# A change to a kernel

A Trainium2 kernel in raw Bass for eight cores. Each change is traced through the code before it is run; then its result is given, and at the end why.

## The inputs

The reference program's inputs, by name, type and shape, before any split over the cores:

~~~text
L0_attn_x: float32 [2, 4096, 2048]
L0_attn_w_dq: float32 [2048, 128]
L0_attn_gamma_q: float32 [128]
L0_attn_w_uq: float32 [128, 2048]
L0_attn_w_dkv: float32 [2048, 192]
L0_attn_gamma_kv: float32 [128]
L0_attn_w_ukv: float32 [128, 1280]
L0_attn_w_o: float32 [4096, 2048]
L0_ffn_w_up: float32 [4096, 2048]
L0_ffn_w_down: float32 [2048, 4096]
~~~

## The kernel

This version passes the check below. Parts that the changes do not touch are left out, as marked.

~~~python
import contextlib
import numpy as np
import ml_dtypes
import concourse.bass as bass
import concourse.mybir as mybir
from concourse.bass_utils import run_bass_kernel_spmd
F32 = mybir.dt.float32
BF16 = mybir.dt.bfloat16
FP16 = mybir.dt.float16
I32 = mybir.dt.int32
I16 = mybir.dt.int16
AF = mybir.ActivationFunctionType
# ... lines 13 to 16 left out
H, NKV = 16, 4
# ... lines 18 to 23 left out
P = 128
NCH = 8
OWN = 8
# ... lines 27 to 30 left out
    def __init__(self, at=None):
        self.known = at
        self.at = {}
# ... lines 34 to 44 left out
def ap3(tensor, off, dims, row=0):
    return bass.AP(tensor, off + row * dims[0][0], dims)
# ... lines 47 to 50 left out
def attention_pairs():
    pairs = []
    for i in range(OWN):
        for g in range(NKV):
# ... lines 55 to 57 left out
            for kt in range(0, 4 * i, 2):
                runs.append(([(kt, 0, 0, 512), (kt + 1, 0, 512, 512)], False))
# ... lines 60 to 94 left out
def _write(c):
# ... lines 96 to 116 left out
    def sem(name):
        return top.enter_context(nc.semaphore(name))
    with top:
# ... lines 120 to 122 left out
            end[0] += nbytes
            return end[0] - nbytes
        def at(name, cols, dtype, off, rows=P):
            return nc.alloc_sbuf_tensor_at(name, [rows, cols], dtype, offset=off)
        R_W = region(65536)
        R_Q = region(32768)
        R_Y = region(32768)
        R_R = region(24576)
        R_K = region(32768)
        R_I = region(16384)
        R_S = region(4096)
        Q4 = [at(f"q4_{i}", D, BF16, R_Q + 4096 * i) for i in range(OWN)]
        ring = [at(f"ring{i}", D, F32, R_R + 8192 * i) for i in range(3)]
        ring += [at(f"ring{i + 3}", D, F32, R_Y + 8192 * i) for i in range(2)]
        ring += [at("ring5", D, F32, R_I)]
        ringi = [r.bitcast(I32) for r in ring]
        Kf = at("kf", NCH * D, BF16, R_K)
        zt = at("zt", S, BF16, R_Y + 16384)
        E = [at(f"e{i}", 1024, BF16, R_Y + 24576 + 2048 * i) for i in range(3)]
        wuvb = at("wuvb", 8 * CKV, BF16, R_Y + 24576 + 6144)
        o_ = R_W
        xT = [at(f"xT{i}", D, BF16, o_ + 4096 * i) for i in range(6)]
        wdkvb = at("wdkvb", 16 * 192, BF16, o_ + 24576)
        wdqb = at("wdqb", D, BF16, o_ + 30720)
        wuqb = at("wuqb", D, BF16, o_ + 34816)
# ... lines 148 to 157 stand in the diff
        cqT = at("cqT", P, BF16, o_ + 57088)
        wukb = at("wukb", 256, BF16, o_ + 57344)
        bsA = at("bsA", 60, F32, o_ + 58880)
        mvA = at("mvA", 20, F32, o_ + 59136)
        gw0 = at("gw0", 8, F32, o_ + 59456)
        xo = [at(f"xo{i}", 512, BF16, o_ + 59808 + 1024 * i) for i in range(4)]
        wdqf = at("wdqf", D, F32, R_K + 8192)
        wdkvf = at("wdkvf", 16 * 192, F32, R_K + 16384)
        ksq = at("ksq", D, BF16, R_I)
        qsq = at("qsq", D, BF16, R_I + 4096)
        wuqf = at("wuqf", D, F32, R_I + 8192)
        wuvf = at("wuvf", 8 * CKV, F32, R_W)
        Wp = [at(f"wp{h}", D, BF16, R_W + 4096 * h) for h in range(H)]
        wob = [at(f"wob{i}", D, BF16, R_I + 4096 * ((i + 2) % 4)) for i in range(4)]
        Ob = [at(f"ob{i}", 512, BF16, R_S + 1024 * i) for i in range(2)]
        dg = [at(f"dg{i}", 512, BF16, R_S + 2048 + 1024 * i) for i in range(2)]
        ObE = [at(f"obe{i}", 512, BF16, R_W + 59808 + 1024 * i) for i in range(4)]
        dgE = at("dge", 512, BF16, R_W + 55296)
        def ob_of(n):
            return ObE[n] if n < 4 else Ob[n % 2]
        def dg_of(n):
            return dgE if n < 4 else dg[n % 2]
        hT = at("hT", 32 * 1024, BF16, R_W)
        hTi = at("hTi", 32 * 1024, I16, R_W)
        hmx = at("hmx", 1024, F32, R_I + 8192)
# ... lines 183 to 209 left out
        supv, rsupv, sdnv, rsdnv = small("supv", 1), small("rsupv", 1), small("sdnv", 1), small("rsdnv", 1)
        sq1, sq127, srow2 = small("sq1", OWN), small("sq127", OWN), small("srow2", OWN)
        dn1536 = small("dn1536", 1)
        sc = small("sc", 48)
# ... lines 214 to 219 left out
        ps = top.enter_context(nc.psum_tensor("ps", [P, 4096], F32))
        psb = ps.bitcast(BF16)
        psh = ps.bitcast(FP16)
        def bank(b):
            return ps[:, b * 512:(b + 1) * 512]
# ... lines 225 to 238 left out
        pe2, dve2, act2, pool2 = sem("pe_att"), sem("dve_att"), sem("act_att"), sem("pool_att")
# ... lines 240 to 242 left out
        FEW, EARLY = 5, 8
# ... lines 244 to 268 left out
        def consumed(e, item):
# ... lines 270 to 272 left out
            elif kind == "wo":
                e.wait_ge(pool2, c("pool2", "wo", k))
            elif kind == "ws" and k < 48:
                e.wait_ge(dve2, c("dve2", "ws", k))
            elif kind == "ws":
# ... lines 278 to 282 left out
        with nc.Block() as blk:
            @blk.sync
            def _(s):
# ... lines 286 to 295 left out
                for item in STREAM[:N5]:
# ... lines 297 to 300 left out
                    elif item == ("x", 4):
# ... lines 302 to 328 left out
            def _(p):
# ... lines 330 to 339 left out
                def ksquare(r):
# ... lines 341 to 344 left out
                    p.tensor_tensor(ksq[:], k_, k_, op=ALU.mult).then_inc(pool1, 1)
                    c.up("pool1", "ksq", r)
                def qsquare(r):
                    p.wait_ge(act1, c("act1", "qc", r))
                    p.wait_ge(dve1, c("dve1", "qT", r))
                    p.wait_ge(pe1, c("pe1", "qn", r - 1))
                    p.tensor_tensor(qsq[:], Q4[r][:], Q4[r][:], op=ALU.mult).then_inc(pool1, 1)
                    c.up("pool1", "qsq", r)
# ... lines 353 to 358 left out
                p.tensor_tensor(w3, w3, ap3(constf, 2, [[NCF, P], [0, 8], [1, P]]), op=ALU.mult).then_inc(pool1, 1)
# ... lines 360 to 367 left out
                qsquare(6)
                ksquare(7)
                qsquare(7)
                for n in range(32):
# ... lines 372 to 374 left out
                    elif n == 2:
# ... lines 376 to 378 left out
                def clip(n):
                    if n >= 8:
                        p.wait_ge(pe4_, c("pe", "w", n - 8))
                    elif n == 4:
# ... lines 383 to 397 left out
            def _(e):
                def main(r, k):
                    at0 = (r % 2) * 1024
# ... lines 401 to 407 left out
                    for q_ in range(4):
                        dc = 4 * k + q_
                        for j in range(4):
                            if j == 2:
                                e.matmul(ps[:, at0 + 384:at0 + 512],
                                         xo[n % 4][:, q_ * P:(q_ + 1) * P],
                                         wdqb[:, dc * P:(dc + 1) * P], start=False, stop=dc == 15)
                            o_ = at0 + (j // 2) * 512 + (j % 2) * 192
                            i = e.matmul(ps[:, o_:o_ + 192], xT[n % 6][:, q_ * 512 + j * P:q_ * 512 + (j + 1) * P],
# ... lines 417 to 420 left out
                def turn(r):
# ... lines 422 to 428 left out
                    o_ = 2 * ((r % 2) * 1024 + 896)
                    e.transpose(psb[:, o_:o_ + P], cqb[:], iden)
                    for j in range(4):
                        i = e.transpose(psb[64:128, 4 * 1024 + 512 + j * P:4 * 1024 + 512 + (j + 1) * P],
                                        krb[:, j * 64:(j + 1) * 64], iden)
# ... lines 434 to 456 left out
                def qturn(r):
                    e.wait_ge(dve1, c("dve1", "qrope", r))
                    e.wait_ge(act1, c("act1", "uq", r, 2))
                    for h in range(H):
# ... lines 461 to 463 left out
                def knorm(r):
                    e.wait_ge(dve1, c("dve1", "qrope", r))
# ... lines 466 to 471 left out
                def qnorm(r):
# ... lines 473 to 475 left out
                    elif r == 6:
                        e.wait_ge(act1, c("act1", "uq", 7, 0))
                    else:
                        e.wait_ge(dve2, c("dve2", "ot", 3))
# ... lines 480 to 506 left out
                def scores(k):
                    p_ = PAIRS[k]
                    i_, g = p_.n // 4, p_.n % 4
                    at0 = 1536 if k < EARLY and k % 2 else k % 2 * 1024
                    if k >= 2:
                        e.wait_ge(act2, c("act2", "exp", k - 2))
                    elif k == 1:
# ... lines 514 to 516 left out
                    if k == EARLY + 1:
                        e.wait_ge(dve2, c("dve2", "o", 3))
                    for kt, j, o_, w in p_.tiles:
                        ko = (kt // 4) * D + g * 512 + (kt % 4) * P
# ... lines 521 to 524 left out
                        i = e.matmul(ps[:, at0 + o_:at0 + o_ + w], Kf[:, ko:ko + P], rhs, start=True, stop=not p_.diag)
                        if p_.diag:
                            i = e.matmul(ap3(ps, at0 + o_, [[4096, P], [w // 4, 4], [1, 32]]), iden,
# ... lines 528 to 530 left out
                def values(k):
                    p_ = PAIRS[k]
                    e.wait_ge(act2, c("act2", "exp", k))
                    if p_.first and p_.n >= 6:
                        e.wait_ge(dve2, c("dve2", "o", p_.n - 2))
                    elif p_.first and p_.n == 5:
                        e.wait_ge(dve1, c("dve1", "qT", 7))
                    elif p_.first and p_.n == 4:
                        e.wait_ge(dve1, c("dve1", "qred", 6))
                    elif p_.first and p_.n >= 1:
                        e.wait_ge(dve2, c("dve2", "o", p_.n - 1))
                    elif p_.first:
                        e.wait_ge(pool1, c("pool1", "z"))
                    ob = slot_bank(p_.n) * 512
                    for a, (kt, j, o_, w) in enumerate(p_.tiles):
                        dst = ap3(ps, ob + 32 * j, [[4096, P], [P, 4], [1, P - 32 * j]]) if j else ps[:, ob:ob + 512]
                        i = e.matmul(dst, zt[:, kt * P:(kt + 1) * P], E[k % 3][:, o_:o_ + w],
# ... lines 548 to 550 left out
                def unit(u):
# ... lines 552 to 554 left out
                    if u:
                        e.wait_ge(dve2, c("dve2", "wp", u - 1))
# ... lines 557 to 564 left out
                def sums(n):
                    e.wait_ge(dve2, c("dve2", "o", n))
                    if n == 4:
                        e.wait_ge(dve1, c("dve1", "kred", 7))
                    elif n:
                        e.wait_ge(dve2, c("dve2", "ot", n - 1))
                    else:
                        e.wait_ge(act1, c("act1", "qc", 7))
                    for b in range(4):
                        i = e.matmul(bank(norm_bank(n))[:, b:b + 1], ob_of(n)[0:1, b * P:(b + 1) * P], onesb[0:1, 0:1],
                                     start=True, stop=True)
                    i.then_inc(pe2, 1)
                    c.up("pe2", "l", n)
                def spread(n):
                    e.wait_ge(dve2, c("dve2", "dg", n))
                    e.matmul(bank(norm_bank(n)), onesb[:], dg_of(n)[:], start=True, stop=True).then_inc(pe2, 1)
                    c.up("pe2", "bc", n)
# ... lines 582 to 595 left out
                values(2)
                scores(4)
                qturn(7)
                values(3)
                scores(5)
                values(4)
                knorm(7)
                scores(6)
                values(5)
                qnorm(6)
                scores(7)
                values(6)
                scores(8)
                values(7)
                scores(9)
                NP_ = len(PAIRS)
                for k in range(EARLY, NP_ + 5):
                    if k < NP_:
                        e.wait_ge(act2, c("act2", "exp", k))
                    if k + 2 < NP_:
                        scores(k + 2)
                    if k == 20:
                        qnorm(7)
                    elif k == 25:
                        bound(1)
# ... lines 621 to 629 stand in the diff
                    if t:
                        e.wait_ge(dve3, c("dve3", "y", t - 1, k))
                    elif k == 0:
                        e.wait_ge(dve2, c("dve2", "wp", 63))
                    if k == 0:
                        e.wait_ge(dve2, c("dve2", "ot", 4 * t + 3))
                    for h in range(H):
                        i = e.matmul(bank(k), Q4[t][:, h * P:(h + 1) * P], Wp[h][:, k * 512:(k + 1) * 512],
                                     start=h == 0, stop=h == H - 1)
                    i.then_inc(pe3, 1)
                    c.up("pe3", "out", t, k)
                def xturn(t):
                    e.wait_ge(dve3, c("dve3", "xq", t))
                    if t:
                        e.wait_ge(dve3, c("dve3", "xT", t - 1))
                        e.wait_ge(act3, c("act3", "xT", t - 1))
                    else:
                        e.wait_ge(dve3, c("dve3", "su"))
                    for half in range(2):
                        for b in range(8):
                            dc = half * 8 + b
                            i = e.transpose(bankh(6 + half)[:, b * P:(b + 1) * P], xq[t][:, dc * P:(dc + 1) * P], iden16[:])
                        i.then_inc(pe3, 1)
                        c.up("pe3", "xT", t, half)
                for t in range(OWN):
# ... lines 655 to 660 stand in the diff
                        if k == 0 and t >= 2:
                            xturn(t - 2)
                        elif k == 2 and t == 7:
                            xturn(6)
                def up(ic, b, half):
                    bnk = UP_BANK[half][b]
                    if ic:
                        e.wait_ge(dve4_, c("dve", "h", ic - 1, b, half))
                    else:
                        e.wait_ge(dve3, c("dve3", "xT", 4 * half + 3))
                        e.wait_ge(act3, c("act3", "xT", 4 * half + 3))
                        if bnk < 4:
                            e.wait_ge(dve3, c("dve3", "y", 7, bnk))
                        elif bnk == 7:
                            e.wait_ge(dve4_, c("dve", "sd"))
                    last = b == 3 and half == 1
                    for k in range(16):
                        n = ic * 4 + k // 4
                        if k % 4 == 0:
                            e.wait_ge(pool4_, c("pool", "wq", n))
                        i = e.matmul(bank(bnk), wq[n % 8][:, k % 4 * 512 + b * P:k % 4 * 512 + (b + 1) * P],
                                     ap3(xqA, half * 4 * D + k * P, [[OWN * D, P], [D, 4], [1, P]]),
                                     start=k == 0, stop=k == 15)
                        if last and k % 4 == 3:
                            i.then_inc(pe4_, 1)
# ... lines 686 to 688 left out
                        elif ic == 7 and k == 8 and (b, half) == (1, 1):
# ... lines 690 to 702 left out
                def spread_scale(half):
                    e.wait_ge(dve4_, c("dve", "hscale", half))
                    e.wait_ge(dve4_, c("dve", "h", 7, 2 * half, half))
                    for j in range(4):
                        i = e.matmul(bank(SCALE_BANK[half])[:, j * P:(j + 1) * P],
                                     ap3(sc, 24 + 4 * half + j, [[48, P], [0, P]]), idenf[:], start=True, stop=True)
                    i.then_inc(pe4_, 1)
                    c.up("pe", "scale", half)
                def down_first(half):
                    for k in range(32):
# ... lines 713 to 717 left out
                        for q in range(4 * half, 4 * half + 4):
                            if k == 0:
                                if q == 0:
                                    e.wait_ge(dve4_, c("dve", "turned", 0))
                                elif q == 3:
                                    e.wait_ge(dve4_, c("dve", "h", 7, 0, 1))
                                elif q == 4:
                                    e.wait_ge(dve4_, c("dve", "turned", 1))
                                elif q == 5:
                                    e.wait_ge(dve4_, c("dve", "h", 7, 3, 1))
                                elif q == 6:
                                    e.wait_ge(dve4_, c("dve", "round", 0, 15))
                                elif q == 7:
# ... lines 731 to 744 left out
                        elif half == 0 and k == 23:
                            spread_scale(1)
                def down(oc, q, half):
                    if half == 0:
                        if oc > 1:
                            e.wait_ge(dve4_, c("dve", "y", oc - 1, q))
                        elif q == 3:
# ... lines 752 to 769 left out
                for ic in range(8):
                    for half in range(2):
                        for b in range(4):
# ... lines 773 to 775 left out
                            elif ic == 0 and half == 1 and b == 1:
# ... lines 777 to 786 left out
            def _(v):
                def done1(ins, *name):
                    ins.then_inc(dve1, 1)
                    c.up("dve1", *name)
                def own1():
                    v.wait_ge(dve1, c.now("dve1"))
                done1(v.memset(onesf[:], 1.0))
                done1(v.memset(onesb[:], 1.0))
                v.wait_ge(wdkv_landed, 16)
                done1(v.tensor_copy(wdkvb[:], wdkvf[:]), "wdkv")
                v.wait_ge(consts, NCONST)
                done1(v.tensor_scalar(wukb[:], constf[:, 130:386], constf[:, 0:1], None, op0=ALU.mult))
                def wuq_scaled():
                    v.wait_ge(wuq_landed, 16)
                    done1(v.tensor_scalar(wuqb[:], wuqf[:], constf[:, 1:2], None, op0=ALU.mult))
                def norm(r):
                    at0 = (r % 2) * 1024
                    spots = [at0, at0 + 192, at0 + 512, at0 + 704, at0 + 384]
                    v.wait_ge(pe1, c("pe1", "x", 4 * r + 3))
                    for k, o_ in enumerate(spots):
                        done1(v.bn_stats(bsA[:, 6 * k:6 * k + 6], ps[:, o_:o_ + P]))
                    own1()
                    if r:
                        v.wait_ge(act1, c("act1", "rstd", r - 1))
                    for k in range(5):
                        done1(v.bn_aggr(mvA[:, 2 * k:2 * k + 2], bsA[:, 6 * k:6 * k + 6]))
                    own1()
                    var = ap3(mvA, 1, [[20, P], [2, 5]])
                    done1(v.tensor_scalar(var, var, float(EPS), None, op0=ALU.add), "var", r)
                    rk = rkt[r % 2]
                    v.wait_ge(rk_landed[r % 2], 16 * (r // 2 + 1))
# ... lines 818 to 835 stand in the diff
                    v.wait_ge(act1, c("act1", "rstd", r))
                    for k, o_ in enumerate(spots):
                        dst = zt[:, (4 * r + k) * P:(4 * r + k + 1) * P] if k < 4 else cqb[:]
                        done1(v.tensor_scalar(dst, ps[:, o_:o_ + P], mvA[:, 2 * k:2 * k + 1], mvA[:, 2 * k + 1:2 * k + 2],
                                              op0=ALU.subtract, op1=ALU.mult), *(("z", r) if k == 4 else ()))
                def turned(r):
                    v.wait_ge(pe1, c("pe1", "T", r))
                    if r:
                        v.wait_ge(pe1, c("pe1", "kn", r - 1))
                    done1(v.tensor_copy(zT[:], bankb(4)[:, 0:512]), "zT", r)
                    if r:
                        v.wait_ge(pe1, c("pe1", "uq", r - 1))
                    o_ = 2 * ((r % 2) * 1024 + 896)
                    done1(v.tensor_copy(cqT[:], psb[:, o_:o_ + P]), "cqT", r)
                    done1(v.tensor_copy(ap3(Kf, r * D, [[NCH * D, 64], [512, 4], [1, 512]], 64),
                                        ap3(psb, 4 * 1024 + 512, [[8192, 64], [0, 4], [1, 512]], 64)), "kr", r)
# ... lines 852 to 869 stand in the diff
                def qcopy(r):
                    v.wait_ge(pe1, c("pe1", "qT", r))
                    done1(v.tensor_copy(Q4[r][:, 0:1024], bankb(5)), "qT", r)
                def qred(r):
                    v.wait_ge(pe1, c("pe1", "qn", r))
                    done1(v.tensor_reduce(qm[0:4, r:r + 1], bank(NORM_BANK["q", r])[0:4, :], axis=AX.X, op=ALU.max), "qred", r)
                def bound_of(b):
                    lo, hi = BOUNDS[b]
                    own1()
                    done1(v.tensor_reduce(kmx[0:4, :], km[0:4, 0:hi], axis=AX.X, op=ALU.max))
                    own1()
                    done1(v.tensor_scalar(rt[0:4, lo:hi], qm[0:4, lo:hi], kmx[0:4, 0:1], None, op0=ALU.mult), "kq2", b)
                def bound_rows(b):
                    lo, hi = BOUNDS[b]
                    v.wait_ge(act1, c("act1", "root", b))
                    done1(v.tensor_tensor(ap3(ex, 4 * lo, [[32, 4], [4, hi - lo], [1, 4]]),
                                          ap3(rt, lo, [[8, 4], [1, hi - lo], [0, 4]]),
                                          ap3(constb, 0, [[NCB, 4], [0, hi - lo], [1, 4]]), op=ALU.mult), "bound", b)
                def bound_spread(b):
                    lo, hi = BOUNDS[b]
                    v.wait_ge(pe1, c("pe1", "bound", b))
                    done1(v.tensor_scalar(negB[:, 4 * lo:4 * hi], bank(BOUND_BANK[b])[:, 4 * lo:4 * hi], -CSC, None,
                                          op0=ALU.mult), "negB", b)
                for r in range(1, NCH):
                    norm(r - 1)
                    if r == 1:
                        wuq_scaled()
                    if r >= 2:
                        qrope(r - 2)
# ... lines 899 to 906 left out
                qrope(6)
# ... lines 908 to 911 left out
                def done2(ins, *name):
                    ins.then_inc(dve2, 1)
                    c.up("dve2", *name)
                def unnormed(n):
                    v.wait_ge(pe2, c("pe2", "pv", LAST_OF[n]))
                    if n >= 6:
                        v.wait_ge(pe2, c("pe2", "l", n - 2))
                        v.wait_ge(dve2, c("dve2", "ot", n - 2))
                    done2(v.tensor_copy(ob_of(n)[:], bank(slot_bank(n))), "o", n)
                def weigh(n):
# ... lines 922 to 924 left out
                    if n not in (0, 4, 5):
                        v.wait_ge(dve2, c("dve2", "dg", last))
                    done2(v.reciprocal(rec[:, r0:r0 + 4], bank(norm_bank(n))[:, 0:4]))
                    v.wait_ge(dve2, c.now("dve2"))
                    if n not in (0, 4, 5):
                        v.wait_ge(pe2, c("pe2", "bc", last))
                    done2(v.tensor_tensor(ap3(dg_of(n), 0, [[512, P], [P, 4], [1, P]]),
                                          ap3(constb, 0, [[NCB, P], [0, 4], [1, P]]),
                                          ap3(rec, r0, [[12, P], [1, 4], [0, P]]), op=ALU.mult), "dg", n)
                def normed(n):
                    v.wait_ge(pe2, c("pe2", "bc", n))
                    v.wait_ge(dve2, c("dve2", "o", n))
                    done2(v.tensor_tensor(Q4[n // 4][:, n % 4 * 512:(n % 4 + 1) * 512], ob_of(n)[:], bank(norm_bank(n)),
                                          op=ALU.mult), "ot", n)
# ... lines 939 to 941 left out
                def wsums(k):
                    item = ("ws", k)
                    landed(v, item)
                    done2(v.tensor_reduce(wsum[:, k:k + 1], ring[SLOT[item]][:], axis=AX.X, op=ALU.add,
                                          apply_absolute_value=True), "ws", k)
                unnormed(0)
                qrope(7)
# ... lines 949 to 955 left out
                for k in range(EARLY, len(PAIRS) + 5):
# ... lines 957 to 959 left out
                    elif k == 24:
                        bound_rows(1)
                    elif k == 27:
# ... lines 963 to 973 left out
                def done3(ins, *name):
                    ins.then_inc(dve3, 1)
                    c.up("dve3", *name)
# ... lines 977 to 981 left out
                def scale(out, k, dn, own):
                    dn(v.tensor_scalar(sc[:, k:k + 1], out, float(EPS), None, op0=ALU.max))
                    own()
                    dn(v.reciprocal(sc[:, 16 + k:17 + k], sc[:, k:k + 1]))
                    own()
                def wint(n):
                    landed(v, ("wf", n))
                    s_ = SLOT[("wf", n)]
                    done(v.tensor_scalar(ringi[s_][:], ring[s_][:], (rsupv if n < 32 else rsdnv)[:], None, op0=ALU.mult),
                         "wint", n)
                def wmean(which, s, rs, dn, own, *name):
                    dn(v.tensor_scalar(s[:], bank(7)[:, 0:1], 1.0 / float(IFF * D), float(EPS), op0=ALU.mult, op1=ALU.max))
                    own()
                    dn(v.reciprocal(rs[:], s[:]), *name)
                    own()
                def xcopy(t):
                    v.wait_ge(pe3, c("pe3", "xT", t, 0))
                    done3(v.tensor_scalar(xqT[t][:, 0:1024], bankh(6), 1536.0, None, op0=ALU.subtract), "xT", t)
                v.wait_ge(dve2, c.now("dve2"))
                done3(v.memset(wt[:], 0.0))
                done3(v.memset(dn1536[:], -1536.0))
                v.wait_ge(act2, c("act2", "exp", len(PAIRS) - 1))
                done3(v.tensor_copy(iden16[:], iden), "iden16")
                own3()
                done3(v.tensor_reduce(wt[:, 0:1], wsum[:, 0:32], axis=AX.X, op=ALU.add), "wtu")
                for t in range(OWN):
                    for k in range(4):
                        cols = y1[t][:, k * 512:(k + 1) * 512]
                        if t == 7 and k == 3:
                            xcopy(6)
                        v.wait_ge(pe3, c("pe3", "out", t, k))
                        v.wait_ge(xres_landed[t], 16)
# ... lines 1014 to 1024 stand in the diff
                    own3()
                    done3(v.tensor_scalar(r_, r_, float(EPS), None, op0=ALU.add), "var", t)
                    v.wait_ge(act3, c("act3", "rstd", t))
                    done3(v.tensor_scalar(y1[t][:], y1[t][:], m_, r_, op0=ALU.subtract, op1=ALU.mult), "x1", t)
                    own3()
                    done3(v.tensor_reduce(sc[:, 32 + t:33 + t], y1[t][:], axis=AX.X, op=ALU.max, apply_absolute_value=True))
                    own3()
                    scale(sc[:, 32 + t:33 + t], t, done3, own3)
                    done3(v.tensor_scalar(sc[:, 16 + t:17 + t], sc[:, 16 + t:17 + t], 127.0, None, op0=ALU.mult))
# ... lines 1034 to 1042 stand in the diff
                done3(v.tensor_scalar(sq127[:], sq1[:], 127.0, None, op0=ALU.mult))
                v.wait_ge(act3, c("act3", "ws", 63))
                done3(v.tensor_reduce(wt[:, 2:3], wsum[:, 32:64], axis=AX.X, op=ALU.add), "wtd")
                own3()
                def own():
                    v.wait_ge(dve4_, c.now("dve"))
                def square(ic, b, half):
                    v.wait_ge(act4_, c("act", "relu", ic, b, half))
                    bnk = bank(UP_BANK[half][b])
                    so_far = hmx[:, half * 512:(half + 1) * 512]
                    if ic or b:
                        v.wait_ge(dve4_, c("dve", "hmx", ic, b - 1, half) if b else c("dve", "hmx", ic - 1, 3, half))
                        done(v.tensor_tensor(so_far, bnk, so_far, op=ALU.max), "hmx", ic, b, half)
                    else:
                        v.wait_ge(spilled[2], 16)
                        done(v.tensor_scalar(so_far, bnk, 0.0, None, op0=ALU.max), "hmx", ic, b, half)
                    if (ic, b) == (7, 3):
                        c.at[("dve", "hmx", half)] = c.now("dve")
                    k = (ic * 4 + b) * 1024 + half * 512
                    done(v.tensor_tensor(hT[:, k:k + 512], bnk, rl[(half * 4 + b) % 2][:], op=ALU.mult), "h", ic, b, half)
                def factors(half):
                    rows = slice(4 * half, 4 * half + 4)
                    big, step, factor = (sc[:, o_ + 4 * half:o_ + 4 * half + 4] for o_ in (40, 8, 24))
                    v.wait_ge(pe4_, c("pe", "turn", half))
                    done(v.tensor_reduce(big, ap3(ps, TURN_BANK[half] * 512, [[4096, P], [P, 4], [1, P]]), axis=AX.X, op=ALU.max),
                         "turned", half)
                    own()
                    done(v.tensor_tensor(step, big, big, op=ALU.mult))
                    own()
                    done(v.tensor_tensor(step, step, sq1[:, rows], op=ALU.mult))
# ... lines 1073 to 1077 left out
                    done(v.tensor_tensor(factor, factor, sq127[:, rows], op=ALU.mult), "hscale", half)
                    done(v.tensor_scalar(srow2[:, rows], step, sdnv[:], 1.0 / 127.0, op0=ALU.mult, op1=ALU.mult))
                def hround(half, k):
                    if k == 0:
                        v.wait_ge(pe4_, c("pe", "scale", half))
                        own()
                    at0 = k * 2048 + half * 512
                    spot = [[32 * 1024, P], [1024, 2], [1, 512]]
                    done(v.tensor_tensor(ap3(hTi, at0, spot), ap3(hT, at0, spot),
                                         ap3(ps, SCALE_BANK[half] * 512, [[4096, P], [0, 2], [1, 512]]), op=ALU.mult),
                         "round", half, k)
                def down(oc, q):
                    v.wait_ge(pe4_, c("pe", "down", oc, q, 1))
                    if oc == 0 and q >= 4:
                        v.wait_ge(res_landed[q - 4], 16)
                    cols = y2[q][:, oc * 512:(oc + 1) * 512]
                    done(v.scalar_tensor_tensor(cols, bank(DOWN_BANK[oc][q]), srow2[:, q:q + 1], cols, op0=ALU.mult, op1=ALU.add),
                         "y", oc, q)
                    own()
                    done(v.bn_stats(bst[:, q * 24 + oc * 6:q * 24 + oc * 6 + 6], cols))
                wint_at = {(0, 1): (6,), (0, 3): (7,), (7, 0): (32, 33), (7, 1): (34,), (7, 2): (35,), (7, 3): (36,)}
                for ic in range(1, 7):
                    for k in range(4):
                        wint_at[ic, 2 * k] = (4 * (ic + 1) + k,)
                for ic in range(8):
# ... lines 1103 to 1116 stand in the diff
                            hround(0, 0)
                        elif (ic, j) == (7, 5):
                            hround(0, 1)
                            hround(0, 2)
                        elif (ic, j) == (7, 6):
                            hround(0, 3)
                            wint(37)
                for k in range(4, 16):
                    hround(0, k)
                    if k == 5:
                        wint(38)
                    elif k == 7:
                        wint(39)
                    elif k == 9:
                        factors(1)
                for k in range(5):
                    hround(1, k)
                for q in range(4):
                    down(0, q)
                    hround(1, 5 + q)
                for k in range(9, 16):
                    if k < 13:
                        wint(31 + k)
                    hround(1, k)
                wint_after = {(0, 7): range(44, 52), (1, 1): (52,), (1, 2): (53,), (1, 3): (54,), (1, 4): (55,),
                              (1, 7): range(56, 60), (2, 1): (60,), (2, 2): (61,), (2, 3): (62,), (2, 4): (63,)}
                for oc in range(4):
                    for q in range(OWN):
# ... lines 1145 to 1148 left out
                        if oc == 3:
# ... lines 1150 to 1152 left out
                            done(v.tensor_scalar(mv[:, q * 2 + 1:q * 2 + 2], mv[:, q * 2 + 1:q * 2 + 2], float(EPS), None,
                                                 op0=ALU.add), "mv", q)
                            v.wait_ge(act4_, c("act", "rstd", q))
                            own()
                            if q == 7:
                                done(v.tensor_scalar(off7[:], mv[:, 14:15], mv[:, 15:16], -1.0, op0=ALU.mult, op1=ALU.mult), "off7")
                            for k in range(2 if q == 7 else 1):
                                cols = y2[q][:, k * 512:(k + 1) * 512] if q == 7 else y2[q][:]
                                done(v.tensor_scalar(cols, cols, mv[:, q * 2:q * 2 + 1], mv[:, q * 2 + 1:q * 2 + 2],
                                                     op0=ALU.subtract, op1=ALU.mult), *(("out7", k) if q == 7 else ("out", q)))
            @blk.scalar
            def _(a):
                def done1(ins, *name):
                    ins.then_inc(act1, 1)
                    c.up("act1", *name)
# ... lines 1168 to 1174 left out
                done1(a.activation(wdqb[:], wdqf[:], AF.Copy), "wdq")
                def rstd(r):
                    var = ap3(mvA, 1, [[20, P], [2, 5]])
                    a.wait_ge(dve1, c("dve1", "var", r))
                    done1(a.activation(var, var, AF.Ln))
                    a.wait_ge(act1, c.now("act1"))
                    done1(a.activation(var, var, AF.Exp, scale=-0.5), "rstd", r)
                def qcopy(r):
                    a.wait_ge(pe1, c("pe1", "qT", r))
                    done1(a.activation(Q4[r][:, 1024:2048], bankb(6), AF.Copy), "qc", r)
                def qsquare(r):
                    a.wait_ge(act1, c("act1", "qc", r))
                    a.wait_ge(dve1, c("dve1", "qT", r))
                    if r:
                        a.wait_ge(pe1, c("pe1", "qn", r - 1))
                    done1(a.activation(qsq[:], Q4[r][:], AF.Square), "qsq", r)
                def keys(r):
                    a.wait_ge(pe1, c("pe1", "kn", r))
                    for odd in range(2):
                        done1(a.activation(ap3(Kf, r * D + odd * 512, [[NCH * D, 64], [1024, 2], [1, 512]]),
                                           ap3(ps, 5 * 512, [[4096, 64], [512, 2], [1, 512]], 64 * odd), AF.Copy),
                              *(("kn", r) if odd else ()))
                def ksquare(r):
                    a.wait_ge(act1, c("act1", "kn", r))
                    a.wait_ge(dve1, c("dve1", "kr", r))
                    if r:
                        a.wait_ge(pe1, c("pe1", "kn2", r - 1))
                    done1(a.activation(ksq[:], Kf[:, r * D:(r + 1) * D], AF.Square), "ksq", r)
                def queries(r):
                    a.wait_ge(pe1, c("pe1", "uq", r))
                    if r:
                        a.wait_ge(pe1, c("pe1", "qT", r - 1))
                    for k in range(3):
                        done1(a.activation(ap3(qtok, 32 * k, [[D, P], [P, H], [1, 32]]),
                                           ap3(ps, (4 + k) * 512, [[4096, P], [32, H], [1, 32]]), AF.Copy), "uq", r, k)
                def root(b):
                    lo, hi = BOUNDS[b]
                    a.wait_ge(dve1, c("dve1", "kq2", b))
                    done1(a.activation(rt[0:4, lo:hi], rt[0:4, lo:hi], AF.Ln))
                    a.wait_ge(act1, c.now("act1"))
                    done1(a.activation(rt[0:4, lo:hi], rt[0:4, lo:hi], AF.Exp, scale=0.5), "root", b)
                for r in range(1, NCH):
                    rstd(r - 1)
                    if r + 1 < NCH:
                        table(r + 1)
                    if r >= 2:
# ... lines 1221 to 1231 stand in the diff
                    p_ = PAIRS[k]
                    if p_.first and p_.n in (0, 4 * FEW):
                        a.wait_ge(dve1, c("dve1", "negB", 1 if p_.n else 0))
                    a.wait_ge(pe2, c("pe2", "s", k))
                    if k >= 3:
                        a.wait_ge(pe2, c("pe2", "pv", k - 3))
                    at0 = 1536 if k < EARLY and k % 2 else k % 2 * 1024
                    a.activation(E[k % 3][:, 0:p_.width], ps[:, at0:at0 + p_.width], AF.Exp, scale=CSC,
                                 bias=negB[:, p_.n:p_.n + 1]).then_inc(act2, 1)
# ... lines 1241 to 1248 stand in the diff
                exps(2)
                queries(7)
                exps(3)
                qcopy(7)
                for k in range(4, len(PAIRS)):
                    exps(k)
                    if k == 22:
                        root(1)
                def done3(ins, *name):
                    ins.then_inc(act3, 1)
                    c.up("act3", *name)
                def wsums(k):
                    item = ("ws", k)
                    landed(a, item)
                    done3(a.activation(ring[SLOT[item]][:], ring[SLOT[item]][:], AF.Abs, accum_out=wsum[:, k:k + 1]), "ws", k)
                def xcopy(t):
                    a.wait_ge(pe3, c("pe3", "xT", t, 1))
                    done3(a.activation(xqT[t][:, 1024:2048], bankh(7), AF.Identity, bias=dn1536[:]), "xT", t)
                rest = {-1: (48, 49), 0: (50, 51, 52), 1: (53, 54), 2: (55, 56, 57), 3: (58, 59, 60), 4: (61, 62, 63)}
                for k in rest[-1]:
                    wsums(k)
                for t in range(OWN):
                    if t >= 2:
                        xcopy(t - 2)
                    if t == 7:
                        xcopy(6)
                    r_ = mv1[:, 2 * t + 1:2 * t + 2]
                    a.wait_ge(dve3, c("dve3", "var", t))
                    done3(a.activation(r_, r_, AF.Ln))
                    a.wait_ge(act3, c.now("act3"))
                    done3(a.activation(r_, r_, AF.Exp, scale=-0.5), "rstd", t)
# ... lines 1280 to 1293 left out
                def hconvert(half, k):
                    a.wait_ge(dve4_, c("dve", "round", half, k))
                    at0 = k * 2048 + half * 512
                    spot = [[32 * 1024, P], [1024, 2], [1, 512]]
                    done(a.activation(ap3(hT, at0, spot), ap3(hTi, at0, spot), AF.Copy), "conv", half, k)
# ... lines 1299 to 1302 left out
                for ic in range(8):
                    for j in range(8):
                        relu(ic, j % 4, j // 4)
                        if ic == 0 and j == 2:
                            xcopy(7)
                        elif (ic, j) == (7, 4):
                            reload(0)
                            reload(1)
                        elif (ic, j) == (7, 5):
                            hconvert(0, 0)
                            hconvert(0, 1)
                        elif (ic, j) == (7, 6):
# ... lines 1315 to 1337 left out
def _host_inputs(inputs, core):
# ... lines 1339 to 1355 left out
    cols = np.concatenate([96 * np.arange(H)[:, None] + 32 * k + np.arange(32)[None, :] for k in range(3)]
                          + [1536 + np.arange(512).reshape(H, 32)]).reshape(-1)
# ... lines 1358 to 1360 left out
    def rope_cs(dd):
# ... lines 1362 to 1365 left out
        c_, s_ = np.cos(ang.astype(np.float64)), np.sin(ang.astype(np.float64))
# ... lines 1367 to 1402 left out
~~~

## The check

Each version is built for the chip and then run in the instruction-level simulator with its race detector on. The run must end, and the outputs must be finite and agree with the reference within bounds. A version can fail by a data race, a semaphore race, a deadlock, NaN or inf, wrong values, a read of memory that it has not written, or a refusal by the build. The simulator fills memory that was never written with NaN and refuses most reads of bytes that still belong to an earlier tile.

## Change 1, to the kernel above

~~~diff
--- before.py
+++ after.py
@@ -148,10 +148,8 @@
         qtok = at("qtok", D, BF16, o_ + 38912)
         rkt = [at(f"rkt{i}", 256, F32, o_ + 43008 + 1024 * i) for i in range(2)]
         constf = at("constf", NCF, F32, o_ + 45056)
-        kt1 = at("kt1", 256, F32, o_ + 49152)
-        kt2 = at("kt2", 256, F32, o_ + 50176)
-        qt1 = at("qt1", 512, F32, o_ + 51200)
-        qt2 = at("qt2", 512, F32, o_ + 53248)
+        kt = at("kt", 256, F32, o_ + 49152)
+        qt = at("qt", 512, F32, o_ + 53248)
         zT = at("zT", 512, BF16, o_ + 55296)
         krb = at("krb", 256, BF16, o_ + 56320)
         cqb = at("cqb", P, BF16, o_ + 56832)
@@ -621,9 +619,11 @@
                     if k in UNIT_AT:
                         unit(UNIT_AT[k])
                     for n in SPREAD_AT.get(k, ()):
-                        spread(n)
+                        if n < 31:
+                            spread(n)
                     for n in SUMS_AT.get(k, ()):
-                        sums(n)
+                        if n < 31:
+                            sums(n)
                     if k < NP_:
                         values(k)
                 def out(t, k):
@@ -655,6 +655,11 @@
                     for k in range(4):
                         out(t, k)
                         if t == 0 and k == 0:
+                            sums(31)
+                        elif t == 0 and k == 1:
+                            spread(31)
+                        elif t == 1 and k == 0:
+                            e.wait_ge(dve2, c("dve2", "ot", 31))
                             e.wait_ge(dve3, c("dve3", "wtu"))
                             e.matmul(bank(7)[:, 0:2], onesf[:], wt[:, 0:2], start=True, stop=True).then_inc(pe3, 1)
                             c.up("pe3", "su")
@@ -818,18 +823,18 @@
                     if r == 7:
                         bound_rows(0)
                     half = [[256, P], [128, 2], [64, 2], [2, 32]]
+                    here = [ap3(ps, at0 + P + odd, [[4096, P], [512, 2], [192, 2], [2, 32]]) for odd in range(2)]
+                    cos, sin = (ap3(rk, o_, [[256, P], [64, 2], [32, 2], [1, 32]]) for o_ in (0, 128))
                     for odd in range(2):
-                        here = ap3(ps, at0 + P + odd, [[4096, P], [512, 2], [192, 2], [2, 32]])
-                        done1(v.tensor_tensor(ap3(kt1, odd, half), here,
-                                              ap3(rk, 0, [[256, P], [64, 2], [32, 2], [1, 32]]), op=ALU.mult))
-                        done1(v.tensor_tensor(ap3(kt2, 1 - odd, half), here,
-                                              ap3(rk, 128, [[256, P], [64, 2], [32, 2], [1, 32]]), op=ALU.mult))
+                        done1(v.tensor_tensor(ap3(kt, 1 - odd, half), here[odd], sin, op=ALU.mult))
+                    own1()
+                    for odd in range(2):
+                        done1(v.tensor_tensor(here[odd], here[odd], cos, op=ALU.mult))
                     own1()
                     if r:
                         v.wait_ge(pe1, c("pe1", "T", r - 1))
                     for odd in range(2):
-                        these = [[256, P], [2, P]]
-                        done1(v.tensor_tensor(ap3(krb, odd, these), ap3(kt1, odd, these), ap3(kt2, odd, these),
+                        done1(v.tensor_tensor(ap3(krb, odd, half), here[odd], ap3(kt, odd, half),
                                               op=ALU.add if odd else ALU.subtract), *(("krope", r) if odd else ()))
                     if r == 7:
                         bound_spread(0)
@@ -852,18 +857,18 @@
                 def qrope(r):
                     v.wait_ge(pe1, c("pe1", "uq", r))
                     C_ = ap3(constf, 386 + r * 64, [[NCF, P], [0, H], [1, 32]])
-                    done1(v.tensor_tensor(ap3(qt1, 0, [[512, P], [32, H], [1, 32]]),
-                                          ap3(ps, 7 * 512, [[4096, P], [32, H], [1, 32]]), C_, op=ALU.mult))
+                    here = ap3(ps, 7 * 512, [[4096, P], [32, H], [1, 32]])
                     for odd in range(2):
-                        done1(v.tensor_tensor(ap3(qt2, odd, [[512, P], [32, H], [2, 16]]),
+                        done1(v.tensor_tensor(ap3(qt, odd, [[512, P], [32, H], [2, 16]]),
                                               ap3(ps, 7 * 512 + 1 - odd, [[4096, P], [32, H], [2, 16]]),
                                               ap3(constf, 386 + r * 64 + 32 + odd, [[NCF, P], [0, H], [2, 16]]), op=ALU.mult))
+                    own1()
+                    done1(v.tensor_tensor(here, here, C_, op=ALU.mult))
                     own1()
                     if r:
                         v.wait_ge(pe1, c("pe1", "qT", r - 1))
                     done1(v.tensor_tensor(ap3(qtok, 96, [[D, P], [P, H], [1, 32]]),
-                                          ap3(qt1, 0, [[512, P], [32, H], [1, 32]]),
-                                          ap3(qt2, 0, [[512, P], [32, H], [1, 32]]), op=ALU.add), "qrope", r)
+                                          here, ap3(qt, 0, [[512, P], [32, H], [1, 32]]), op=ALU.add), "qrope", r)
                 def kred(r):
                     v.wait_ge(pe1, c("pe1", "kn2", r))
                     done1(v.tensor_reduce(km[0:4, r:r + 1], bank(7)[0:4, :], axis=AX.X, op=ALU.max), "kred", r)
@@ -1014,11 +1019,9 @@
                         done3(v.tensor_tensor(cols, bank(k), cols, op=ALU.add), "y", t, k)
                         own3()
                         done3(v.bn_stats(bst1[:, t * 24 + k * 6:t * 24 + k * 6 + 6], cols))
-                        if t == 0 and k == 1:
+                        if t == 1 and k == 1:
                             v.wait_ge(pe3, c("pe3", "su"))
                             wmean("su", supv, rsupv, done3, own3, "su")
-                        if k == 1 and t >= 2:
-                            xcopy(t - 2)
                     own3()
                     m_, r_ = mv1[:, 2 * t:2 * t + 1], mv1[:, 2 * t + 1:2 * t + 2]
                     done3(v.bn_aggr(mv1[:, 2 * t:2 * t + 2], bst1[:, t * 24:t * 24 + 24]))
@@ -1034,9 +1037,10 @@
                     own3()
                     done3(v.tensor_scalar(xq[t][:], y1[t][:], sc[:, 16 + t:17 + t], 1536.0, op0=ALU.mult, op1=ALU.add),
                           "xq", t)
-                    done3(v.tensor_scalar(sq1[:, t:t + 1], sc[:, t:t + 1], supv[:], 1.0 / 127.0, op0=ALU.mult, op1=ALU.mult))
                     if 1 <= t <= 6:
+                        xcopy(t - 1)
                         wint(t - 1)
+                done3(v.tensor_scalar(sq1[:], sc[:, 0:8], supv[:], 1.0 / 127.0, op0=ALU.mult, op1=ALU.mult))
                 own3()
                 done3(v.tensor_tensor(sq1[:], sq1[:], sq1[:], op=ALU.mult))
                 own3()
@@ -1103,14 +1107,14 @@
                     for j in range(8):
                         for n in wint_at.get((ic, j), ()):
                             wint(n)
+                        if (ic, j) == (0, 0):
+                            xcopy(7)
                         if (ic, j) == (7, 4):
                             factors(0)
                         square(ic, j % 4, j // 4)
                         if (ic, j) == (1, 0):
                             done(v.tensor_copy(idenf[:], iden))
-                        if ic == 0 and j == 2:
-                            xcopy(7)
-                        elif ic == 0 and j == 5:
+                        if ic == 0 and j == 5:
                             v.wait_ge(pe4_, c("pe", "sd"))
                             wmean("sd", sdnv, rsdnv, done, own, "sd")
                         elif (ic, j) == (7, 4):
@@ -1221,11 +1225,10 @@
                         queries(r - 2)
                         ksquare(r - 2)
                         qcopy(r - 2)
+                    if 2 <= r < 7:
                         qsquare(r - 2)
-                    if r < 7:
-                        keys(r - 1)
+                    keys(r - 1)
                 root(0)
-                keys(6)
                 a.wait_ge(pe1, c("pe1", "x", 31))
                 a.dma_start(out=wuvf[:], in_=wuv_t).then_inc(wuv_landed, 16)
                 def exps(k):
@@ -1241,8 +1244,9 @@
                     c.up("act2", "exp", k)
                 rstd(7)
                 queries(6)
+                exps(0)
                 ksquare(6)
-                exps(0)
+                qsquare(5)
                 qcopy(6)
                 exps(1)
                 keys(7)
~~~

### Trace

1. Hunks in order.
- SBUF: `kt1`/`kt2` become `kt` (49152, 1024 B) and `qt1`/`qt2` become `qt` (53248, 2048 B).
- PE attention tail: `spread(n)` and `sums(n)` are skipped for n = 31.
- PE out loop: `sums(31)` follows out(0,0), `spread(31)` follows out(0,1), and the "su" matmul in bank 7 follows out(1,0) behind a wait on "ot",31.
- DVE `norm`: the key rope multiplies in place in PSUM.
- DVE `qrope`: the same in bank 7.
- DVE phase 3: `wmean("su")` moves to t=1,k=1; `xcopy(t-2)` at k=1 becomes `xcopy(t-1)` after "xq"; `sq1` becomes one op after the loop.
- DVE phase 4: `xcopy(7)` moves from j=2 to j=0, before `square`.
- ACT loop: `qsquare` stops at 4, and `keys(6)` runs before `root(0)`.
- ACT after the loop: `exps(0)` precedes `ksquare(6)`, then `qsquare(5)`.

2. Space. `kt` ends at 50176 and `qt` at 55296, where `zT` starts. Both lie inside ranges the old buffers held, and no printed line keeps an old name.

3. Key rope values and operands. `here[odd]` covers fp32 columns at0+128+{0,192,512,704}, 64 wide. The bn and z spots are 128 wide at at0+{0,192,512,704,384}; the second rope range is 320..383 and the fifth spot starts at 384, so none overlap. The order is `kt[1-odd] = here[odd]*sin` for both odds, `own1()`, `here *= cos`, `own1()`, then `krb`. Even gives x0·cos − x1·sin, and odd gives x1·cos + x0·sin, as before. Each instruction has one PSUM and one SBUF tensor input. The Trainium skill's PSUM page allows at most one PSUM tensor input for VectorE and 4-byte writes, and these are fp32.

4. Could PE or ACT enter those banks during the in-place write? `v.wait_ge(pe1, c("pe1", "x", 4 * r + 3))` puts the matmuls of block r behind it. `main(r+1)` uses the other 1024 columns. `turn(r)` transposes `cqb`, which the z operations write after the rope. The entry waits of `main` and `turn` are left out; DVE's last access to these banks before z is unchanged in position. Bank use stays ordered as far as printed.

5. `qrope`, r = 0, 3, 7. Both `qt` ops read the unmodified bank 7, then `own1()`, then `here*C_`, `own1()`, add. The swapped halves therefore see raw values. The add now reads bank 7 after waiting for "qT",r-1. Is the bank released too early? `knorm(r)` and `qturn(r)` wait on "qrope", whose increment is carried by that add. ACT's `queries` reads banks 4 to 6 only. Closed by `e.wait_ge(dve1, c("dve1", "qrope", r))`.

6. `sums(31)`/`spread(31)`. PE: out(0,0) waits "wp",63 and "ot",3; `sums(31)` waits "o",31 and "ot",30; out(0,1); `spread(31)` waits "dg",31. DVE must complete `weigh(31)` and `normed(31)` before its `v.wait_ge(dve2, c.now("dve2"))`, and needs "l",31 and "bc",31. out(0,0) and out(0,1) wait for no phase 3 result, since `if t:` is false. The circle opens unless DVE computes "wp",63 only after `weigh(31)`; that loop body and `UNIT_AT` are left out, so no fault can be shown. Banks 0 and 1 are free because `values` waited for every exp.

7. The "su" matmul overwrites bank 7, perhaps the norm bank. The removed order (after all of the tail) is replaced by `e.wait_ge(dve2, c("dve2", "ot", 31))`, whose op is the last reader of the norm bank. DVE reads "su" at t=1,k=1, after PE has issued out(1,0) and "su". `xturn(0)` at t=2 waits for `c("dve3", "su")`. First use of `rsupv` is `wint(0)` at the end of t=1, after `wmean`'s own wait.

8. `sq1`. `sc[:, 0:8]` is written by `scale` for t=0..7, each followed by `own()`. `supv` is awaited inside `wmean`. At t=0 the old `sq1` would have read an unset `supv`, so moving it was necessary.

9. `xcopy(t-1)` cycles. Trip t=1: DVE waits "xT",0,0. PE must issue out(2,0), which needs y(1,0), already done, then `xturn(0)`, which needs xq(0) and "su". Trip t=4: `xturn(3)` follows out(5,0), which needs y(4,0); it also needs xT(2) from DVE (end of t=3) and from ACT. ACT does `xcopy(2)` at its t=4 ahead of `rstd(4)`, fed by `xturn(2)` in PE's t=4. Trip t=6: `xturn(5)` follows out(7,0), which needs y(6,0). At t=7,k=3 `xcopy(6)` meets `xturn(6)`, issued after out(7,2). All tiles 0..6 are copied once, with no cycle.

10. Can the earlier `xqT` write hit live data? Its DVE guard is now pe3 "xT", already the only PE guard of ACT's half at `[:, 1024:2048]`. Everything read by out(t,·) has finished, since y(t,3) preceded.

11. `xcopy(7)` at (0,0). `up(0,b,0)` waits on xT 3, y(7) where its bank is below 4, and wq 0..3, whose `wint` ran at t=1..4; it needs no "h" while ic=0. `up(0,0,1)` waits xT 7, so `xturn(7)` must come earlier. That call is left out, but it needs only xq 7 and xT 6. DVE blocking before square(0,0) does not stop PE, because relu feeds nothing PE waits on in that half.

12. ACT order: `keys(6)` now precedes `root(0)`. Does "kn",6 depend on root 0? root 0 releases `bound_rows(0)` inside `norm(7)`, which itself waits for "x",31. "kn",6 needs `zT` of block 6 from `turned(6)`. Both issue orders are left out, but `keys(r-1)` in trips 1..6 runs under the same lag, so "kn",6 would belong to trip 7, ahead of the bound. Not decided by a printed line.

13. `exps(0)` before `ksquare(6)` and `qsquare(5)`: the suspicion is knorm(6) or qnorm(5) ahead of scores(0) on PE, which would hang. That PE list is left out. Printed evidence: the sequence `scores(4)`, `qturn(7)`, ..., `knorm(7)`, ..., `qnorm(6)` shows each qnorm one block late, and `FEW` = 5 limits bound 0 to rows 0..4, so qnorm(5) is not needed before it. The old ACT order already had `qcopy(6)` after `exps(0)`, consistent with qturn(6) and then knorm(6) standing after scores(0). `qsquare(5)` keeps its waits on "qc",5, "qT",5 and "qn",4, and Pool's `qsquare(6)` waits "qn",5 before reusing `qsq`.

14. Weighing. No race, wrong value or illegal operand follows from printed lines. The remaining risk is a deadlock through the unseen PE or DVE order in steps 6, 12 and 13. The riskiest new access is the in-place PSUM rope of `qrope` and the reuse of bank 7, closed by the "qrope" wait and the "ot",31 wait. The forecast is a pass, with deadlock the first alternative.

Verdict before the run: it passes the check (chance of passing: 68 in 100).

### Result

The version passed the check. It also gave the right result on a Trainium2 chip.

## Why change 1 passed

A near version read memory that it had not written, or went out of bounds:

~~~text
RuntimeError: Attempt to read data for sbuf tensor supv_172 (id: 135) accessed memory that's uninitialized
~~~

From that version to this one:

~~~diff
--- before.py
+++ after.py
@@ -1038,8 +1038,8 @@
                     done3(v.tensor_scalar(xq[t][:], y1[t][:], sc[:, 16 + t:17 + t], 1536.0, op0=ALU.mult, op1=ALU.add),
                           "xq", t)
-                    done3(v.tensor_scalar(sq1[:, t:t + 1], sc[:, t:t + 1], supv[:], 1.0 / 127.0, op0=ALU.mult, op1=ALU.mult))
                     if 1 <= t <= 6:
                         xcopy(t - 1)
                         wint(t - 1)
+                done3(v.tensor_scalar(sq1[:], sc[:, 0:8], supv[:], 1.0 / 127.0, op0=ALU.mult, op1=ALU.mult))
                 own3()
                 done3(v.tensor_tensor(sq1[:], sq1[:], sq1[:], op=ALU.mult))
~~~

It holds because the scaling of `sq1` moved together with `wmean`. `supv` has one printed writer, `wmean("su", supv, rsupv, done3, own3, "su")`, and this change moves that call from `t == 0 and k == 1` to `t == 1 and k == 1`. The earlier kernel could keep the per-tile line `done3(v.tensor_scalar(sq1[:, t:t + 1], sc[:, t:t + 1], supv[:], ...))` at the end of each trip, because `supv` was already written within trip 0.

The near version kept that per-tile line with the late `wmean`. At the end of t=0 it reads `supv` one trip before any write. The message names exactly that tensor, `supv_172`, as uninitialized. On the in-order VectorE queue no later write can help an earlier read.

The passing version takes all eight columns at once after the loop, from `sc[:, 0:8]` and `supv[:]`. By then t=1 has run `wmean` with its `own()` waits, and every `scale` call has finished behind its own waits. The deciding rule is the check's: a VectorE read of an SBUF tensor never written is refused. The order comes from the code. `rsupv` is also safe: `wint(0)` comes at the end of t=1.

The trace in hindsight. The forecast was right. Step 8 decided it: it says that at t=0 the old `sq1` "would have read an unset `supv`", which is the near version's failure. Step 14 nevertheless names the PSUM rope and bank 7 as riskiest.

Step 4 is false in "DVE's last access to these banks before z is unchanged in position": the last rope access was a `kt2` multiply, and is now the `krb` add, which reads `here[odd]` after the wait on "T",r-1. It is harmless, since the z operations still follow.

Step 7 is wrong that an order was removed and that the wait on "ot",31 replaces it. PE still issues the "su" matmul after `sums(31)` and `spread(31)`. Its kept wait on "wtu" also already places it behind DVE's `v.wait_ge(dve2, c.now("dve2"))`, which by step 6 comes after `normed(31)`, so the new wait repeats an order that the code already had.

Steps 6, 11, 12 and 13 rested on left-out PE or DVE order; step 13 also guessed the extent of bound 0, as `BOUNDS` is not printed. The passing run settles their deadlock doubts.

To carry over. When a change delays the write of a small scalar tensor to a later loop trip, list every reader on that queue and check that its first trip comes after the new write; a per-trip reader may have to leave the loop along with it.
